# A change to a kernel

A Trainium2 kernel in raw Bass. Each change is traced through the code before it is run; then its result is given, and at the end why.

## The inputs

The reference program's inputs, by name, type and shape:

~~~text
x: float32 [8, 128, 512]
ctx_4096: float32 [8, 128, 512]
pos_BxS2: int32 [8, 128]
mask_BxSxS2_ik0: int32 [8, 128, 128]
L0_xattn_Wq: float32 [512, 4096]
L0_xattn_Wk: float32 [512, 1024]
L0_xattn_Wv: float32 [512, 1024]
L0_xattn_Wo: float32 [4096, 512]
L0_ffn_router_w: float32 [512, 16]
L0_ffn_router_b: float32 [16]
L0_ffn_router_bias: float32 [16]
L0_ffn_ew1: float32 [16, 512, 128]
L0_ffn_eb1: float32 [16, 128]
L0_ffn_ew2: float32 [16, 512, 128]
L0_ffn_eb2: float32 [16, 128]
L0_ffn_ew3: float32 [16, 128, 512]
L0_ffn_eb3: float32 [16, 512]
L0_ffn_sw1: float32 [512, 256]
L0_ffn_sb1: float32 [256]
L0_ffn_sw2: float32 [512, 256]
L0_ffn_sb2: float32 [256]
L0_ffn_sw3: float32 [256, 512]
L0_ffn_sb3: float32 [512]
~~~

## The kernel

This version passes the check below. Parts that the changes do not touch are left out, as marked.

~~~python
from contextlib import ExitStack
import numpy as np
import concourse.bass as bass
from concourse import mybir
from concourse.alu_op_type import AluOpType as ALU
ACT = mybir.ActivationFunctionType
AX_X = mybir.AxisListType.X
F32 = mybir.dt.float32
F32R = mybir.dt.float32r
I32 = mybir.dt.int32
P = 128
B = 8
E = 512
C = E // P
T = B * P
NH = 32
G = 8
J = NH // G
HALF = T // 2
TPH = B // 2
MAX_POS = 512
PC = MAX_POS // P
THETA = 10000.0
NE = 16
NX = NE + 2
RG = 4
EPG = NE // RG
SCALE = 1.0 / float(np.sqrt(np.float32(P)))
MASKED = -1.0e9
HUGE = 3.0e38
EPS = 1e-5
OUT_OF_REACH = 1.0e30
MAGIC = float(0x5F3759DF)
EARLY, LATE = range(2)
HALF1 = [("K", 1, 0, 0, EARLY), ("Q", 1, 0, 0, LATE), ("Q", 1, 1, 1, EARLY), ("Q", 1, 2, 1, LATE),
         ("Q", 1, 3, 2, EARLY), ("VT", 1, 0, 2, LATE), ("V", 1, 0, 3, LATE)]
HALF0 = [("K", 0, 0, 4, EARLY), ("Q", 0, 0, 5, EARLY), ("Q", 0, 1, 5, LATE), ("Q", 0, 2, 6, EARLY),
         ("Q", 0, 3, 7, LATE), ("VT", 0, 0, 8, LATE), ("V", 0, 0, 9, LATE)]
NP0 = len(HALF0)
PROJECTIONS = HALF1 + HALF0
NP = len(PROJECTIONS)
STEPS = B + 2
PROLOGUE_Q = list(range(NP0 + 1, NP0 + 1 + J))
PROLOGUE_V = list(range(NP0 + 1 + J, NP))
STAGED = range(2 * TPH, 3 * TPH)
STATS_STEP, NORM_STEP, TURN_STEP, INNER_STEP = 5, 6, 7, 8
D2 = P // 2
WEIGHTS = ["k", "q0", "q1", "q2", "q3", "v"]
SPLIT_STEP = [1, 2, 2, 3, 4, 5]
NW = len(WEIGHTS)
def is_roped(p):
    return p[0] in ("Q", "K")
NR0 = sum(map(is_roped, HALF0))
NR = sum(map(is_roped, PROJECTIONS))
def weight_of(kind, j):
    return WEIGHTS.index({"Q": f"q{j}", "K": "k", "VT": "v"}[kind])
def made_before(g, n):
    return g * NP + NP0 + n
def roped_before(g, n):
    return g * NR + NR0 + sum(map(is_roped, PROJECTIONS[:n]))
def made_in(s, when, last):
    return [n for n in range(NP0 if last else NP) if PROJECTIONS[n][3:] == (s, when)]
def place(kind, h, j=0):
    return next(n for n, p in enumerate(PROJECTIONS) if p[:3] == (kind, h, j))
def build(nc, x, ctx_in, pos, mask, wq, wkv, wo, rw, rb, rbias, w12, w3, b3, rope, iota, ident_in, out):
    with ExitStack() as stack:
        def sb(name, shape, dt=F32):
            return stack.enter_context(nc.sbuf_tensor(f"sb_{name}", shape, dt))
        def sem(name):
            return stack.enter_context(nc.semaphore(f"s_{name}"))
        bank = [stack.enter_context(nc.psum_tensor(f"bank{i}_ps", [P, 512], F32)) for i in range(8)]
# ... lines 72 to 74 left out
        ctx_hi = sb("ctx_hi", [P, C, T], F32R)
        ctx_lo = sb("ctx_lo", [P, C, T], F32R)
# ... lines 77 to 93 left out
        capped = sb("capped", [P, 2, J, P])
        probs = sb("probs", [P, 2, J, P])
# ... lines 96 to 104 left out
        ident = sb("ident", [P, P])
        iota_t = sb("iota_t", [P, PC])
        stats = sb("stats", [P, B, 6])
        mean_var = sb("mean_var", [P, B, 2])
        var_eps = sb("var_eps", [P, B])
        minus_half = sb("minus_half", [P, B])
        rstd = sb("rstd", [P, B])
        tmp8 = sb("tmp8", [P, B])
        rw_hi = sb("rw_hi", [P, C, NE], F32R)
        rw_lo = sb("rw_lo", [P, C, NE], F32R)
        def normed(b):
            return q_t[:, b % TPH, b // TPH * HALF:(b // TPH + 1) * HALF]
# ... lines 117 to 124 left out
        after = wkv_raw[:, :, :, :].rearrange("p a c n -> p (a c n)")
# ... lines 126 to 138 left out
        logits_t = cos_t[0:NE, :]
        gates_t = sin_t[0:NE + 1, :]
        b3_sb = v_t[0:NE + 1, :]
        ew_raw, ew_hi, ew_lo = wq_raw, wq_hi, wq_lo
        ew3_both = wo_raw[:, :, :].rearrange("p j e -> p (j e)")
        tab_hi, tab_lo = (w[:, 1, :, :] for w in (wkv_hi, wkv_lo))
        staging = probs[:, :, :, :].rearrange("p a j n -> p a (j n)")
        beats = r2.rearrange("p b (i k) -> p b i k", i=RG)
        ties = r3.rearrange("p b (i k) -> p b i k", i=RG)
        x_loaded = [sem(f"x_loaded{h}") for h in range(2)]
        ctx_loaded = [sem(f"ctx_loaded{h}") for h in range(2)]
        pos_loaded = sem("pos_loaded")
        mask_loaded = sem("mask_loaded")
# ... lines 152 to 157 left out
        cast_done = sem("cast_done")
        chain = sem("chain")
        normed_ready = sem("normed_ready")
# ... lines 161 to 168 left out
        trig_ready = sem("trig_ready")
# ... lines 170 to 191 left out
        stats_ready = sem("stats_ready")
        logits_ready = sem("logits_ready")
        logits_copied = sem("logits_copied")
        logits_turned = sem("logits_turned")
# ... lines 196 to 198 left out
        gates_ready = sem("gates_ready")
# ... lines 200 to 202 left out
        staged = sem("staged")
        staged_split = sem("staged_split")
        rstd_ready = sem("rstd_ready")
# ... lines 206 to 216 left out
        h2_ready = sem("h2_ready")
        silu_done = sem("silu_done")
        h_done = sem("h_done")
        h_hi_done = sem("h_hi_done")
        h_split = sem("h_split")
        y_ready = sem("y_ready")
        y_added = sem("y_added")
        stored = sem("stored")
        def half(h):
            return slice(h * HALF, (h + 1) * HALF)
        def tile_cols(b):
            return slice(b * P, (b + 1) * P)
        def turn_bank(n):
            if n < 2 * B:
                return bank[4 + n % 4]
            return bank[n % 2 if n < 2 * B + TPH else 2 + n % 2]
        def split_before(n):
            return n if n < STAGED[0] else n - len(STAGED)
        def ew_slot(e):
            return 2 if isinstance(e, int) and e == 1 else 0
        def ew3_raw(e):
            first = (E + 2) * at_start(e, 1)
            return ew3_both[:, first:first + E + 2]
        def ew3_half(w, e):
            return w[:, int(at_start(e, 1)), :, :].rearrange("p c n -> p (c n)")
        def inner_before(e, h):
            if at_start(e, 0) and h == 1:
                return 2
            if at_start(e, 1) and h == 0:
                return 1
            return e * 2 + h
        def at_start(g, n):
            return isinstance(g, int) and g == n
        def in_step(s):
            return s < B, 1 <= s <= B, 2 <= s <= B + 1
        block = stack.enter_context(nc.Block())
        @block.sync
        def _(sp):
# ... lines 255 to 258 left out
            sp.dma_start(acc[:, halves[0], :], x[:, halves[0], :]).then_inc(x_loaded[0], 16)
            sp.dma_start(ident[:], ident_in).then_inc(consts_loaded, 16)
            sp.dma_start(ctx_raw, ctx_in[:, halves[0], :]).then_inc(ctx_loaded[0], 16)
            sp.dma_start(wkv_raw[:], wkv[0]).then_inc(wqkv_loaded, 16)
# ... lines 263 to 297 left out
        def _(pe):
            def product(out_ap, st_hi, st_lo, mv_hi, mv_lo, first, last):
                pe.matmul(out_ap, st_lo, mv_hi, start=first, stop=False)
                pe.matmul(out_ap, st_hi, mv_lo, start=False, stop=False)
                return pe.matmul(out_ap, st_hi, mv_hi, start=False, stop=last)
            def project(n, g):
                kind, h, j = PROJECTIONS[n][:3]
                of = g + 1 - h
                dst = bank[(NP0 + n) % 2]
                if not (isinstance(g, int) and made_before(g, n) < 2):
                    pe.wait_ge(proj_read, made_before(g, n) - 1)
                if kind == "V":
                    pe.wait_ge(proj_read, made_before(g, place("VT", h)) + 1)
                    for i in range(TPH):
                        ins = pe.transpose(dst[:, tile_cols(i)], v_t[:, tile_cols(i)], ident[:, :])
                    ins.then_inc(proj_ready, 1)
                    return
                if h == 0:
                    pe.wait_ge(wqkv_split, of * NW + weight_of(kind, j) + 1)
                elif at_start(g, 0) and kind == "K":
                    pe.wait_ge(staged_split, len(STAGED))
                elif at_start(g, 0) and kind == "Q" and j == 0:
                    pe.wait_ge(turned_split, split_before(2 * B))
                w_hi, w_lo = (wq_hi, wq_lo) if kind == "Q" else (wkv_hi, wkv_lo)
                slot = {"Q": j, "K": 0, "VT": 1}[kind]
                m_hi, m_lo = (act_hi, act_lo) if kind == "Q" else (ctx_hi, ctx_lo)
                for c in range(C):
                    ins = product(dst[:, :], w_hi[:, slot, c, :], w_lo[:, slot, c, :],
                                  m_hi[:, c, half(h)], m_lo[:, c, half(h)], c == 0, c == C - 1)
                ins.then_inc(proj_ready, 1)
            def turn_tile(src, n):
                earlier_tile = n - (TPH if n < 2 * B else 2)
                if n in range(TPH, 2 * B) or n - 2 * B in (2, 3, 6, 7):
                    if earlier_tile in STAGED:
                        pe.wait_ge(staged, earlier_tile - STAGED[0] + 1)
                    else:
                        pe.wait_ge(turned_split, split_before(earlier_tile) + 1)
                for c in range(C):
                    ins = pe.transpose(turn_bank(n)[:, tile_cols(c)], src[:, c * P:(c + 1) * P], ident[:, :])
                ins.then_inc(turned, 1)
            def expert_inner(e, h, a):
                if a == 0:
                    if h == 0:
                        pe.wait_ge(ew_split, e * 2 + 2)
                    if not at_start(e, 0):
                        pe.wait_ge(h_done, inner_before(e - 1, h) + 1)
                for c in range(C):
                    ins = product(bank[2 * h + a][:, :], ew_hi[:, ew_slot(e) + a, c, :], ew_lo[:, ew_slot(e) + a, c, :],
                                  act_hi[:, c, half(h)], act_lo[:, c, half(h)], c == 0, c == C - 1)
                ins.then_inc((h1_ready, h2_ready)[a], 1)
            def expert_out(e, b, biases=False):
                if b == 0:
                    pe.wait_ge(ew3_split, e + 1)
                if b % TPH == 0:
                    pe.wait_ge(h_split, inner_before(e, b // TPH) + 1)
                if not (at_start(e, 0) and b < 4):
                    pe.wait_ge(y_added, e * B + b - 3)
                dst = bank[4 + b % 4][:, :]
                if biases:
                    pe.matmul(dst, gates_t[:, tile_cols(b)], b3_sb, start=True, stop=False)
                product(dst, h_hi[:, b // TPH, tile_cols(b % TPH)], h_lo[:, b // TPH, tile_cols(b % TPH)],
                        ew3_half(wkv_hi, e), ew3_half(wkv_lo, e), not biases, True).then_inc(y_ready, 1)
            def router(h):
                for c in range(C):
                    ins = product(bank[h][0:NE, :], rw_hi[:, c, :], rw_lo[:, c, :], act_hi[:, c, half(h)],
                                  act_lo[:, c, half(h)], c == 0, c == C - 1)
                ins.then_inc(logits_ready, 1)
            def attend(g, last):
                for s in range(STEPS):
                    a, t, w = in_step(s)
                    if a:
                        if s in (0, TPH):
                            pe.wait_ge(roped, roped_before(g, 0 if s == 0 else NP0))
                        if not (isinstance(g, int) and g == 0 and s < 2):
                            pe.wait_ge(scores_capped, g * B + s - 1)
# ... lines 373 to 402 left out
                    if t:
                        b = s - 1
                        if b in (0, TPH):
                            pe.wait_ge(proj_read, made_before(g, 0 if b == 0 else NP0))
                        pe.wait_ge(probs_split, g * B + b + 1)
                        product(bank[5][:, :], v_hi[:, b, :], v_lo[:, b, :], probs_hi[:, :], probs_lo[:, :],
                                True, True).then_inc(o_ready, 1)
                    for n in made_in(s, LATE, last):
                        project(n, g)
                    if last and s == INNER_STEP:
                        expert_inner(0, 0, 1)
            def cos_sin(h):
                for c in range(PC):
                    n = h * PC + c
                    pe.wait_ge(hot_ready, n + 1)
                    pe.matmul(bank[2 + h][:, :], tab_lo[:, c, :], one_hot[n % 4], start=(c == 0), stop=False)
                    pe.matmul(bank[2 + h][:, :], tab_hi[:, c, :], one_hot[n % 4],
                              start=False, stop=(c == PC - 1)).then_inc(hot_used, 1)
            pe.wait_ge(tab_split, 1)
            cos_sin(0)
            pe.wait_ge(consts_loaded, 16)
            pe.wait_ge(ctx_loaded[0], 16)
            for b in range(TPH):
                turn_tile(ctx_raw[:, b, :], b)
            for b in range(TPH):
                pe.wait_ge(normed_ready, b + 1)
                turn_tile(normed(b), TPH + b)
            cos_sin(1)
            pe.wait_ge(turned_split, TPH)
            project(NP0, -1)
            pe.wait_ge(turned_split, 2 * TPH)
            project(PROLOGUE_Q[0], -1)
            pe.wait_ge(ctx_loaded[1], 16)
            for b in range(TPH):
                turn_tile(ctx_raw2[:, b, :], STAGED[b])
            for n in PROLOGUE_Q[1:] + PROLOGUE_V[:1]:
# ... lines 439 to 442 left out
            project(PROLOGUE_V[1], -1)
            pe.wait_ge(trig_ready, 8)
            attend(0, False)
            with pe.Fori(1, G - 1) as g:
# ... lines 447 to 458 left out
            pe.wait_ge(rw_split, 1)
            pe.wait_ge(h_done, 2)
            router(0)
            pe.wait_ge(turned_split, split_before(3 * B))
            for a in range(2):
                expert_inner(0, 1, a)
            router(1)
            pe.wait_ge(logits_copied, 2)
            for b in range(B):
                ins = pe.transpose(bank[0][:, b * NE:(b + 1) * NE], logits_t[:, tile_cols(b)], ident[0:NE, 0:NE])
            ins.then_inc(logits_turned, 1)
            for b in range(TPH, B):
                expert_out(0, b)
            for a in range(2):
                expert_inner(1, 1, a)
            for b in range(B):
                expert_out(1, b)
            pe.wait_ge(gates_ready, 1)
            for i in range(B):
                ins = pe.transpose(bank[i // TPH][0:NE + 1, tile_cols(i % TPH)], gates[:, i, 1:NX], ident[:, :])
            ins.then_inc(gates_turned, 1)
            pe.wait_ge(gates_copied, 2)
            def expert(e, biases=False):
                for h in range(2):
                    for a in range(2):
                        expert_inner(e, h, a)
                for b in range(B):
                    expert_out(e, b, biases)
            with pe.Fori(2, NX - 1) as e:
                expert(e)
            pe.wait_ge(b3_loaded, 16)
            expert(NX - 1, True)
        @block.scalar
        def _(act):
            def turn_hi(n, dst):
                act.wait_ge(turned, n + 1)
                nc.scalar.copy(dst, turn_bank(n)[:, :].rearrange("p (c t) -> p c t", c=C)).then_inc(turned_hi, 1)
            def split_qkv(i, g):
                w = WEIGHTS[i]
                if w[0] == "q":
                    src, dst = wq_raw[:, int(w[1])], wq_hi[:, int(w[1])]
                else:
                    src, dst = wkv_raw[:, "kv".index(w)], wkv_hi[:, "kv".index(w)]
                if isinstance(g, int) and g == 0:
                    if i == 0:
                        act.wait_ge(wqkv_loaded, 16)
                    if WEIGHTS[i] == "v":
                        act.wait_ge(hot_used, 2 * PC)
                    if i == 1:
                        act.wait_ge(wq0_loaded, 16)
                else:
                    if i == 0:
                        act.wait_ge(wqkv_loaded, g * 32 + 16)
                    kind = {"q": "Q", "k": "K", "v": "VT"}[w[0]]
                    act.wait_ge(proj_ready, made_before(g - 1, place(kind, 1, int(w[1]) if w[0] == "q" else 0)) + 1)
                nc.scalar.copy(dst, src).then_inc(wqkv_hi, 1)
            def split_wo(j, g):
                if j == 0:
                    act.wait_ge(wo_loaded, g * 16 + 16)
                    if not (isinstance(g, int) and g == 0):
                        act.wait_ge(out_ready, g * B)
                nc.scalar.copy(wo_hi[:, j, :], wo_raw[:, j, :]).then_inc(wo_hi_done, 1)
            def project_hi(n, g):
                kind, h, j = PROJECTIONS[n][:3]
                if kind == "V":
                    act.wait_ge(proj_ready, made_before(g, n) + 1)
                    nc.scalar.copy(v_hi[:, h * TPH:(h + 1) * TPH, :],
                                   bank[(NP0 + n) % 2][:, :].rearrange("p (b d) -> p b d", d=P)).then_inc(proj_hi, 1)
            def expert_w(e):
                if at_start(e, 0):
                    act.wait_ge(ew0_loaded, 16)
                else:
                    act.wait_ge(ew_loaded, e * 16)
                if isinstance(e, int) and e < 2:
                    act.wait_ge(proj_ready, G * NP)
                else:
                    act.wait_ge(h2_ready, e * 2)
                for a in range(ew_slot(e), ew_slot(e) + 2):
                    nc.scalar.copy(ew_hi[:, a], ew_raw[:, a]).then_inc(ew_hi_done, 1)
            def expert_w3(e):
                if at_start(e, 0):
                    act.wait_ge(ew30_loaded, 16)
                else:
                    act.wait_ge(ew3_loaded, e * 16)
                if not (isinstance(e, int) and e < 2):
                    act.wait_ge(y_ready, e * B)
                nc.scalar.copy(ew3_half(wkv_hi, e), ew3_raw(e)[:, 0:E]).then_inc(ew3_hi_done, 1)
            def expert_inner(e, h):
                n = inner_before(e, h)
                act.wait_ge(h1_ready, n + 1)
                nc.scalar.activation(silu_t[:, h, :], bank[2 * h][:, :], ACT.Silu,
                                     bias=ew3_raw(e)[:, E:E + 1], scale=1.0).then_inc(silu_done, 1)
                act.wait_ge(h_done, n + 1)
                if at_start(e, 1) and h == 0:
                    act.wait_ge(y_ready, TPH)
                nc.scalar.copy(h_hi[:, h, :], h_t[:, h, :]).then_inc(h_hi_done, 1)
            def logits_out(h):
                act.wait_ge(logits_ready, h + 1)
                nc.scalar.copy(logits_t[:, half(h)], bank[h][0:NE, :]).then_inc(logits_copied, 1)
            def attend(g, last, first=False):
                for s in range(STEPS):
                    a, t, w = in_step(s)
                    if t:
                        act.wait_ge(probs_turned, g * B + s)
                        nc.scalar.copy(probs_hi[:, :], bank[4][:, :]).then_inc(probs_hi_done, 1)
                    if last and s == TURN_STEP:
                        for b in range(TPH):
# ... lines 566 to 589 left out
                    if last and s == INNER_STEP:
                        expert_inner(0, 0)
            def cos_sin(h):
                act.wait_ge(hot_used, (h + 1) * PC)
                nc.scalar.copy(cos_t[0:D2, half(h)], bank[2 + h][0:D2, :]).then_inc(trig_ready, 1)
                nc.scalar.copy(cos_t[D2:P, half(h)], bank[2 + h][0:D2, :]).then_inc(trig_ready, 1)
                nc.scalar.copy(sin_t[0:D2, half(h)], bank[2 + h][D2:P, :]).then_inc(trig_ready, 1)
                nc.scalar.mul(sin_t[D2:P, half(h)], bank[2 + h][D2:P, :], -1.0).then_inc(trig_ready, 1)
            act.wait_ge(rope_loaded, 16)
            nc.scalar.copy(tab_hi, rope_tab).then_inc(tab_hi_done, 1)
            for b in range(TPH):
                turn_hi(b, ctx_hi[:, :, tile_cols(b)])
            split_qkv(0, 0)
            for b in range(TPH):
                turn_hi(TPH + b, act_hi[:, :, tile_cols(b)])
            cos_sin(0)
            for i in range(1, NW - 1):
                split_qkv(i, 0)
            cos_sin(1)
            split_qkv(NW - 1, 0)
            for i, n in enumerate(STAGED):
                turn_hi(n, ctx_hi[:, :, tile_cols(TPH + i)])
                if i >= 2:
                    act.wait_ge(staged_split, i - 1)
                nc.scalar.copy(staging[:, i % 2, :], turn_bank(n)[:, :]).then_inc(staged, 1)
            for b in range(TPH):
                turn_hi(3 * TPH + b, act_hi[:, :, tile_cols(TPH + b)])
            project_hi(NP - 1, -1)
            for j in range(J):
                split_wo(j, 0)
            attend(0, False, True)
# ... lines 621 to 625 left out
                turn_hi(2 * B + b, act_hi[:, :, tile_cols(b)])
            logits_out(0)
            expert_inner(0, 1)
            logits_out(1)
            act.wait_ge(route_max, 1)
            nc.scalar.activation(r2, r1, ACT.Exp).then_inc(route_exp, 1)
            expert_inner(1, 1)
            expert_w(2)
            act.wait_ge(gates_turned, 1)
            for h in range(2):
                nc.scalar.copy(gates_t[:, half(h)], bank[h][0:NE + 1, :]).then_inc(gates_copied, 1)
            def expert(e):
                expert_w3(e)
                for h in range(2):
                    expert_inner(e, h)
            with act.Fori(2, NX - 1) as e:
                expert(e)
                expert_w(e + 1)
            expert(NX - 1)
        @block.gpsimd
        def _(pool):
            def low(dst, raw, hi):
                return nc.gpsimd.tensor_tensor(dst, raw, hi.bitcast(F32), ALU.subtract)
            count = [0]
            def link(ins):
                count[0] += 1
                ins.then_inc(pool_chain, 1)
                pool.wait_ge(pool_chain, count[0])
            def invert_std(h, tiles):
                cols = slice(h * TPH, (h + 1) * TPH)
                y, v, m, t = rstd[:, cols], var_eps[:, cols], minus_half[:, cols], tmp8[:, cols]
                pool.wait_ge(stats_ready, 2 * tiles)
                link(nc.gpsimd.tensor_scalar(v, mean_var[:, cols, 1], EPS, None, ALU.add))
                link(nc.gpsimd.tensor_scalar(y.bitcast(I32), v.bitcast(I32), -0.5, MAGIC, ALU.mult, ALU.add))
                link(nc.gpsimd.tensor_scalar(m, v, -0.5, None, ALU.mult))
                for i in range(3):
                    link(nc.gpsimd.tensor_tensor(t, y, y, ALU.mult))
                    link(nc.gpsimd.tensor_tensor(t, t, m, ALU.mult))
                    link(nc.gpsimd.tensor_scalar(t, t, 1.5, None, ALU.add))
                    ins = nc.gpsimd.tensor_tensor(y, y, t, ALU.mult)
                    if i < 2:
                        link(ins)
                ins.then_inc(rstd_ready, 1)
            def split_qkv(i, g):
                w = WEIGHTS[i]
                pool.wait_ge(wqkv_hi, g * NW + i + 1)
                if w[0] == "q":
                    j = int(w[1])
                    ins = low(wq_lo[:, j], wq_raw[:, j], wq_hi[:, j])
                else:
                    a = "kv".index(w)
                    ins = low(wkv_lo[:, a], wkv_raw[:, a], wkv_hi[:, a])
                ins.then_inc(wqkv_split, 1)
            def split_wo(j, g):
                pool.wait_ge(wo_hi_done, g * J + j + 1)
                low(wo_lo[:, j, :], wo_raw[:, j, :], wo_hi[:, j, :]).then_inc(wo_split, 1)
            def rotate(n, g):
                kind, h, j = PROJECTIONS[n][:3]
                if not is_roped(PROJECTIONS[n]):
                    return
                part = roped_before(0, n) % 2
                pool.wait_ge(proj_read, made_before(g, n) + 1)
                dst = q_t[:, j, half(h)] if kind == "Q" else k_t[:, half(h)]
                nc.gpsimd.tensor_tensor(dst, rope_a[:, part, :], rope_b[:, part, :], ALU.add).then_inc(roped, 1)
            def attend(g, last, first=False):
                for s in range(STEPS):
                    if s > 0:
                        for n in made_in(s - 1, LATE, last):
                            rotate(n, g)
                    if s == 0 and not first:
                        for j in range(J):
                            split_wo(j, g)
                    if not last:
                        for i in range(NW):
                            if SPLIT_STEP[i] == s:
                                split_qkv(i, g + 1)
                    for n in made_in(s, EARLY, last):
                        rotate(n, g)
                    if last and s in (5, 6):
                        expert_w(s - 5)
                    if last and s == STATS_STEP:
                        invert_std(0, B + TPH)
                    if last and s in (7, 8):
                        expert_w3(s - 7)
            def expert_w(e):
                for a in range(2):
                    pool.wait_ge(ew_hi_done, e * 2 + a + 1)
                    b = ew_slot(e) + a
                    low(ew_lo[:, b], ew_raw[:, b], ew_hi[:, b]).then_inc(ew_split, 1)
            def expert_w3(e):
                pool.wait_ge(ew3_hi_done, e + 1)
                low(ew3_half(wkv_lo, e), ew3_raw(e)[:, 0:E], ew3_half(wkv_hi, e)).then_inc(ew3_split, 1)
            pool.wait_ge(tab_hi_done, 1)
            low(tab_lo, rope_tab, tab_hi).then_inc(tab_split, 1)
            invert_std(0, TPH)
            for i in range(3):
                split_qkv(i, 0)
            rotate(NP0, -1)
            for i in range(3, 5):
                split_qkv(i, 0)
            rotate(PROLOGUE_Q[0], -1)
            split_qkv(5, 0)
            for i, n in enumerate(STAGED):
                if i < 3:
                    rotate(PROLOGUE_Q[1 + i], -1)
                if i == 3:
                    invert_std(1, B)
                pool.wait_ge(staged, i + 1)
                low(ctx_lo[:, :, tile_cols(TPH + i)], staging[:, i % 2, :].rearrange("p (c t) -> p c t", c=C),
                    ctx_hi[:, :, tile_cols(TPH + i)]).then_inc(staged_split, 1)
            for j in range(J):
                split_wo(j, 0)
            attend(0, False, True)
            with pool.Fori(1, G - 1) as g:
                attend(g, False)
            attend(G - 1, True)
            pool.wait_ge(router_loaded, 48)
            nc.gpsimd.memset(gates[:, :, :], 1.0).then_inc(order_ready, 1)
            for e in range(NE):
                nc.gpsimd.memset(firsts[:, e:e + 1], float(NE - e)).then_inc(order_ready, 1)
            for i in range(RG):
                for k in range(RG):
                    nc.gpsimd.memset(earlier[:, i, k:k + 1], float(k < i)).then_inc(order_ready, 1)
            invert_std(1, 2 * B)
            with pool.Fori(2, NX) as e:
                expert_w(e)
                expert_w3(e)
        @block.vector
        def _(dve):
            count = [0]
            def link(ins):
                count[0] += 1
                ins.then_inc(chain, 1)
                dve.wait_ge(chain, count[0])
            def tile_stats(b, done):
                nc.vector.bn_stats(stats[:, b, :], acc[:, b, :]).then_inc(stats_ready, 1)
                dve.wait_ge(stats_ready, 2 * done + 1)
                nc.vector.bn_aggr(mean_var[:, b, :], stats[:, b, :]).then_inc(stats_ready, 1)
            def normalise(h, n):
                dve.wait_ge(rstd_ready, n)
                for b in range(h * TPH, (h + 1) * TPH):
                    nc.vector.tensor_scalar(normed(b), acc[:, b, :], mean_var[:, b, 0:1], rstd[:, b:b + 1],
                                            ALU.subtract, ALU.mult).then_inc(normed_ready, 1)
            def turn_lo(n, hi, lo):
                dve.wait_ge(turned_hi, n + 1)
                nc.vector.tensor_tensor(lo, turn_bank(n)[:, :].rearrange("p (c t) -> p c t", c=C), hi.bitcast(F32),
                                        ALU.subtract).then_inc(turned_split, 1)
            def project_out(n, g):
                kind, h, j = PROJECTIONS[n][:3]
                dve.wait_ge(proj_ready, made_before(g, n) + 1)
                src = bank[(NP0 + n) % 2]
                if kind == "VT":
                    nc.vector.tensor_copy(v_t[:, :], src[:, :]).then_inc(proj_read, 1)
                elif kind == "V":
                    dve.wait_ge(proj_hi, g * 2 + 3 - h)
                    tiles = slice(h * TPH, (h + 1) * TPH)
                    nc.vector.tensor_tensor(v_lo[:, tiles, :], src[:, :].rearrange("p (b d) -> p b d", d=P),
                                            v_hi[:, tiles, :].bitcast(F32), ALU.subtract).then_inc(proj_read, 1)
                else:
                    r = roped_before(0, n) % 2
                    if not (isinstance(g, int) and roped_before(g, n) < 2):
                        dve.wait_ge(roped, roped_before(g, n) - 1)
                    nc.vector.tensor_tensor(rope_a[:, r, :], src[:, :], cos_t[:, half(h)], ALU.mult)
                    nc.vector.tensor_tensor(rope_b[D2:P, r, :], src[0:D2, :], sin_t[0:D2, half(h)], ALU.mult)
                    nc.vector.tensor_tensor(rope_b[0:D2, r, :], src[D2:P, :], sin_t[D2:P, half(h)],
                                            ALU.mult).then_inc(proj_read, 1)
            def attend(g, last):
                for s in range(STEPS):
# ... lines 794 to 822 left out
                    if w:
                        b = s - 2
                        dve.wait_ge(out_ready, g * B + b + 1)
                        nc.vector.tensor_tensor(acc[:, b, :], acc[:, b, :], bank[6 + b % 2][:, :],
                                                ALU.add).then_inc(out_added, 1)
                    if t:
                        dve.wait_ge(o_hi_done, g * B + s)
# ... lines 830 to 835 left out
                        for n in made_in(s, LATE, last):
                            project_out(n, g)
                    if last and s == NORM_STEP:
                        normalise(0, 3)
                    if last and s == INNER_STEP:
                        expert_inner(0, 0)
            def expert_inner(e, h):
                n = inner_before(e, h)
                dve.wait_ge(h2_ready, n + 1)
                dve.wait_ge(silu_done, n + 1)
                nc.vector.scalar_tensor_tensor(out=h_t[:, h, :], in0=bank[2 * h + 1][:, :],
                                               scalar=ew3_raw(e)[:, E + 1:E + 2], in1=silu_t[:, h, :],
                                               op0=ALU.add, op1=ALU.mult).then_inc(h_done, 1)
                dve.wait_ge(h_hi_done, n + 1)
                nc.vector.tensor_tensor(h_lo[:, h, :], h_t[:, h, :], h_hi[:, h, :].bitcast(F32),
                                        ALU.subtract).then_inc(h_split, 1)
            def expert_added(e, tiles):
                for b in tiles:
                    dve.wait_ge(y_ready, e * B + b + 1)
                    nc.vector.scalar_tensor_tensor(out=acc[:, b, :], in0=bank[4 + b % 4][:, :],
                                                   scalar=gates[:, b, bass.ds(e, 1)], in1=acc[:, b, :],
                                                   op0=ALU.mult, op1=ALU.add).then_inc(y_added, 1)
            def hot(n):
                if n >= len(one_hot):
                    dve.wait_ge(hot_used, n - len(one_hot) + 1)
                nc.vector.tensor_scalar(one_hot[n % len(one_hot)], pos_f[:, half(n // PC)],
                                        iota_t[:, n % PC:n % PC + 1], None, ALU.is_equal).then_inc(hot_ready, 1)
            dve.wait_ge(pos_loaded, 32)
            nc.vector.tensor_copy(pos_f, pos_i).then_inc(cast_done, 1)
            dve.wait_ge(cast_done, 1)
            for n in range(PC):
                hot(n)
            dve.wait_ge(x_loaded[0], 16)
            for b in range(TPH):
                tile_stats(b, b)
            for n in range(PC, 2 * PC):
                hot(n)
            normalise(0, 1)
            for b in range(TPH):
                turn_lo(b, ctx_hi[:, :, tile_cols(b)], ctx_lo[:, :, tile_cols(b)])
            dve.wait_ge(mask_loaded, 16)
            nc.vector.tensor_scalar(cap[:, :, :], mask_i, 0.0, -HUGE, ALU.is_equal, ALU.mult).then_inc(cast_done, 1)
            for b in range(TPH):
                turn_lo(TPH + b, act_hi[:, :, tile_cols(b)], act_lo[:, :, tile_cols(b)])
            dve.wait_ge(cast_done, 2)
            nc.vector.tensor_scalar(cap[:, :, :], cap[:, :, :], HUGE, MASKED, ALU.add, ALU.add).then_inc(cast_done, 1)
            dve.wait_ge(trig_ready, 4)
            project_out(NP0, -1)
            dve.wait_ge(x_loaded[1], 16)
            for b in range(TPH, B):
                tile_stats(b, b)
                if b < B - 1:
                    project_out(PROLOGUE_Q[b - TPH], -1)
            project_out(PROLOGUE_Q[-1], -1)
            project_out(PROLOGUE_V[0], -1)
            normalise(1, 2)
            for b in range(TPH):
                turn_lo(3 * TPH + b, act_hi[:, :, tile_cols(TPH + b)], act_lo[:, :, tile_cols(TPH + b)])
            project_out(PROLOGUE_V[1], -1)
            dve.wait_ge(trig_ready, 8)
            dve.wait_ge(cast_done, 3)
            attend(0, False)
            with dve.Fori(1, G - 1) as g:
# ... lines 899 to 910 left out
            def over(ap, n):
                return ap.unsqueeze(2).to_broadcast([P, B, n])
            dve.wait_ge(logits_turned, 1)
            logits = bank[0][:, 0:B * NE].rearrange("p (b e) -> p b e", e=NE)
            bias_b = rb_sb.unsqueeze(1).to_broadcast([P, B, NE])
            nc.vector.tensor_tensor(r3, logits, bias_b, ALU.add).then_inc(logits_read, 1)
            dve.wait_ge(logits_read, 1)
            link(nc.vector.tensor_reduce(s8, r3, AX_X, ALU.max))
# ... lines 919 to 929 left out
            link(nc.vector.tensor_tensor(ties, ties, earlier.unsqueeze(1).to_broadcast([P, B, RG, RG]), ALU.mult))
            link(nc.vector.tensor_tensor(beats, of_k, of_i, ALU.is_gt))
            link(nc.vector.tensor_tensor(beats, beats, ties, ALU.add))
            link(nc.vector.reduce_sum(keep, beats, AX_X))
            link(nc.vector.tensor_scalar(keep, keep, 1.5, None, ALU.is_lt))
            expert_added(0, range(TPH, B))
            keep_e = keep[:, :, :].unsqueeze(3).to_broadcast([P, B, RG, EPG])
            def v4_of(r):
                return r.rearrange("p b (g e) -> p b g e", e=EPG)
            link(nc.vector.tensor_tensor(v4_of(r3), v4_of(r1), keep_e, ALU.mult))
            link(nc.vector.tensor_scalar(keep, keep, 1.0, OUT_OF_REACH, ALU.subtract, ALU.mult))
            link(nc.vector.tensor_tensor(v4_of(r3), v4_of(r3), keep_e, ALU.add))
            for k in range(2):
# ... lines 943 to 947 left out
                if k == 0:
                    link(nc.vector.tensor_copy(r4, r2))
                    link(nc.vector.scalar_tensor_tensor(out=r3, in0=r2, scalar=-HUGE, in1=r3, op0=ALU.mult, op1=ALU.add))
                else:
                    link(nc.vector.tensor_tensor(r4, r4, r2, ALU.add))
            nc.vector.tensor_tensor(gates[:, :, 1:NE + 1], r1, r4, ALU.mult).then_inc(gates_ready, 1)
            expert_inner(1, 1)
            expert_added(1, range(B))
            with dve.Fori(2, NX) as e:
                expert_inner(e, 0)
                expert_inner(e, 1)
                expert_added(e, range(B))
def _rope_table():
    inv = (np.float32(1.0) / np.power(np.float32(THETA), np.arange(0, P, 2, dtype=np.float32) / np.float32(P))).astype(np.float32)
    f = np.arange(MAX_POS, dtype=np.float32)[:, None] * inv[None, :]
    tab = np.concatenate([np.cos(f), np.sin(f)], 1).astype(np.float32)
    return np.ascontiguousarray(tab.reshape(PC, P, P).transpose(1, 0, 2))
def kernel(x, ctx_4096, pos_BxS2, mask_BxSxS2_ik0, L0_xattn_Wq, L0_xattn_Wk, L0_xattn_Wv, L0_xattn_Wo,
# ... lines 966 to 970 left out
    def around(routed, shared):
        return np.concatenate([shared[:1], routed, shared[1:]])
# ... lines 973 to 999 left out
    for name, value in arrays.items():
        arrays[name] = value = np.ascontiguousarray(value)
        args.append(nc.dram_tensor(name, value.shape, mybir.dt.from_np(value.dtype), kind="ExternalInput").ap())
    args.append(nc.dram_tensor("out", (P, B, E), F32, kind="ExternalOutput").ap())
# ... lines 1004 to 1007 left out
~~~

## The check

Each version is built for the chip and then run in the instruction-level simulator with its race detector on. The run must end, and the outputs must be finite and agree with the reference within bounds. A version can fail by a data race, a semaphore race, a deadlock, NaN or inf, wrong values, a read of memory that it has not written, or a refusal by the build. The simulator fills memory that was never written with NaN and refuses most reads of bytes that still belong to an earlier tile.

## Change 1, to the kernel above

~~~diff
--- before.py
+++ after.py
@@ -32,9 +32,9 @@
 OUT_OF_REACH = 1.0e30
 MAGIC = float(0x5F3759DF)
 EARLY, LATE = range(2)
-HALF1 = [("K", 1, 0, 0, EARLY), ("Q", 1, 0, 0, LATE), ("Q", 1, 1, 1, EARLY), ("Q", 1, 2, 1, LATE),
-         ("Q", 1, 3, 2, EARLY), ("VT", 1, 0, 2, LATE), ("V", 1, 0, 3, LATE)]
-HALF0 = [("K", 0, 0, 4, EARLY), ("Q", 0, 0, 5, EARLY), ("Q", 0, 1, 5, LATE), ("Q", 0, 2, 6, EARLY),
+HALF1 = [("K", 1, 0, 0, EARLY), ("Q", 1, 0, 0, LATE), ("Q", 1, 1, 1, EARLY), ("Q", 1, 2, 2, EARLY),
+         ("Q", 1, 3, 3, EARLY), ("VT", 1, 0, 3, LATE), ("V", 1, 0, 4, EARLY)]
+HALF0 = [("K", 0, 0, 4, LATE), ("Q", 0, 0, 5, EARLY), ("Q", 0, 1, 6, EARLY), ("Q", 0, 2, 7, EARLY),
          ("Q", 0, 3, 7, LATE), ("VT", 0, 0, 8, LATE), ("V", 0, 0, 9, LATE)]
 NP0 = len(HALF0)
 PROJECTIONS = HALF1 + HALF0
@@ -46,7 +46,7 @@
 STATS_STEP, NORM_STEP, TURN_STEP, INNER_STEP = 5, 6, 7, 8
 D2 = P // 2
 WEIGHTS = ["k", "q0", "q1", "q2", "q3", "v"]
-SPLIT_STEP = [1, 2, 2, 3, 4, 5]
+SPLIT_STEP = [1, 2, 3, 4, 5, 6]
 NW = len(WEIGHTS)
 def is_roped(p):
     return p[0] in ("Q", "K")
@@ -142,7 +142,7 @@
         ew_raw, ew_hi, ew_lo = wq_raw, wq_hi, wq_lo
         ew3_both = wo_raw[:, :, :].rearrange("p j e -> p (j e)")
         tab_hi, tab_lo = (w[:, 1, :, :] for w in (wkv_hi, wkv_lo))
-        staging = probs[:, :, :, :].rearrange("p a j n -> p a (j n)")
+        staging = [t[:, i, :, :].rearrange("p j n -> p (j n)") for t in (probs, capped) for i in range(2)]
         beats = r2.rearrange("p b (i k) -> p b i k", i=RG)
         ties = r3.rearrange("p b (i k) -> p b i k", i=RG)
         x_loaded = [sem(f"x_loaded{h}") for h in range(2)]
@@ -245,6 +245,20 @@
             if at_start(e, 1) and h == 0:
                 return 1
             return e * 2 + h
+        def invert_std(engine, link, h):
+            cols = slice(h * TPH, (h + 1) * TPH)
+            y, v, m, t = rstd[:, cols], var_eps[:, cols], minus_half[:, cols], tmp8[:, cols]
+            link(engine.tensor_scalar(v, mean_var[:, cols, 1], EPS, None, ALU.add))
+            link(engine.tensor_scalar(y.bitcast(I32), v.bitcast(I32), -0.5, MAGIC, ALU.mult, ALU.add))
+            link(engine.tensor_scalar(m, v, -0.5, None, ALU.mult))
+            for i in range(3):
+                link(engine.tensor_tensor(t, y, y, ALU.mult))
+                link(engine.tensor_tensor(t, t, m, ALU.mult))
+                link(engine.tensor_scalar(t, t, 1.5, None, ALU.add))
+                ins = engine.tensor_tensor(y, y, t, ALU.mult)
+                if i < 2:
+                    link(ins)
+            ins.then_inc(rstd_ready, 1)
         def at_start(g, n):
             return isinstance(g, int) and g == n
         def in_step(s):
@@ -362,6 +376,11 @@
                     ins = product(bank[h][0:NE, :], rw_hi[:, c, :], rw_lo[:, c, :], act_hi[:, c, half(h)],
                                   act_lo[:, c, half(h)], c == 0, c == C - 1)
                 ins.then_inc(logits_ready, 1)
+            def turn_logits():
+                pe.wait_ge(logits_copied, 2)
+                for b in range(B):
+                    ins = pe.transpose(bank[0][:, b * NE:(b + 1) * NE], logits_t[:, tile_cols(b)], ident[0:NE, 0:NE])
+                ins.then_inc(logits_turned, 1)
             def attend(g, last):
                 for s in range(STEPS):
                     a, t, w = in_step(s)
@@ -424,12 +443,12 @@
             pe.wait_ge(ctx_loaded[0], 16)
             for b in range(TPH):
                 turn_tile(ctx_raw[:, b, :], b)
-            for b in range(TPH):
-                pe.wait_ge(normed_ready, b + 1)
-                turn_tile(normed(b), TPH + b)
             cos_sin(1)
             pe.wait_ge(turned_split, TPH)
             project(NP0, -1)
+            for b in range(TPH):
+                pe.wait_ge(normed_ready, b + 1)
+                turn_tile(normed(b), TPH + b)
             pe.wait_ge(turned_split, 2 * TPH)
             project(PROLOGUE_Q[0], -1)
             pe.wait_ge(ctx_loaded[1], 16)
@@ -463,20 +482,27 @@
             for a in range(2):
                 expert_inner(0, 1, a)
             router(1)
-            pe.wait_ge(logits_copied, 2)
-            for b in range(B):
-                ins = pe.transpose(bank[0][:, b * NE:(b + 1) * NE], logits_t[:, tile_cols(b)], ident[0:NE, 0:NE])
-            ins.then_inc(logits_turned, 1)
             for b in range(TPH, B):
                 expert_out(0, b)
+                if b == TPH + 1:
+                    turn_logits()
             for a in range(2):
                 expert_inner(1, 1, a)
-            for b in range(B):
+            for b in range(TPH):
                 expert_out(1, b)
+            for a in range(2):
+                expert_inner(2, 0, a)
+            for b in range(TPH, B):
+                expert_out(1, b)
+            for a in range(2):
+                expert_inner(2, 1, a)
             pe.wait_ge(gates_ready, 1)
+            pe.wait_ge(h_done, inner_before(2, 0) + 1)
             for i in range(B):
                 ins = pe.transpose(bank[i // TPH][0:NE + 1, tile_cols(i % TPH)], gates[:, i, 1:NX], ident[:, :])
             ins.then_inc(gates_turned, 1)
+            for b in range(B):
+                expert_out(2, b)
             pe.wait_ge(gates_copied, 2)
             def expert(e, biases=False):
                 for h in range(2):
@@ -484,7 +510,7 @@
                         expert_inner(e, h, a)
                 for b in range(B):
                     expert_out(e, b, biases)
-            with pe.Fori(2, NX - 1) as e:
+            with pe.Fori(3, NX - 1) as e:
                 expert(e)
             pe.wait_ge(b3_loaded, 16)
             expert(NX - 1, True)
@@ -531,6 +557,8 @@
                     act.wait_ge(ew_loaded, e * 16)
                 if isinstance(e, int) and e < 2:
                     act.wait_ge(proj_ready, G * NP)
+                elif at_start(e, 2):
+                    act.wait_ge(h2_ready, inner_before(0, 1) + 1)
                 else:
                     act.wait_ge(h2_ready, e * 2)
                 for a in range(ew_slot(e), ew_slot(e) + 2):
@@ -540,7 +568,9 @@
                     act.wait_ge(ew30_loaded, 16)
                 else:
                     act.wait_ge(ew3_loaded, e * 16)
-                if not (isinstance(e, int) and e < 2):
+                if at_start(e, 2):
+                    act.wait_ge(y_ready, B)
+                elif not (isinstance(e, int) and e < 2):
                     act.wait_ge(y_ready, e * B)
                 nc.scalar.copy(ew3_half(wkv_hi, e), ew3_raw(e)[:, 0:E]).then_inc(ew3_hi_done, 1)
             def expert_inner(e, h):
@@ -549,8 +579,8 @@
                 nc.scalar.activation(silu_t[:, h, :], bank[2 * h][:, :], ACT.Silu,
                                      bias=ew3_raw(e)[:, E:E + 1], scale=1.0).then_inc(silu_done, 1)
                 act.wait_ge(h_done, n + 1)
-                if at_start(e, 1) and h == 0:
-                    act.wait_ge(y_ready, TPH)
+                if isinstance(e, int) and e in (1, 2) and h == 0:
+                    act.wait_ge(y_ready, (e - 1) * B + TPH)
                 nc.scalar.copy(h_hi[:, h, :], h_t[:, h, :]).then_inc(h_hi_done, 1)
             def logits_out(h):
                 act.wait_ge(logits_ready, h + 1)
@@ -600,18 +630,18 @@
             for b in range(TPH):
                 turn_hi(b, ctx_hi[:, :, tile_cols(b)])
             split_qkv(0, 0)
+            cos_sin(0)
             for b in range(TPH):
                 turn_hi(TPH + b, act_hi[:, :, tile_cols(b)])
-            cos_sin(0)
             for i in range(1, NW - 1):
                 split_qkv(i, 0)
             cos_sin(1)
             split_qkv(NW - 1, 0)
             for i, n in enumerate(STAGED):
                 turn_hi(n, ctx_hi[:, :, tile_cols(TPH + i)])
-                if i >= 2:
-                    act.wait_ge(staged_split, i - 1)
-                nc.scalar.copy(staging[:, i % 2, :], turn_bank(n)[:, :]).then_inc(staged, 1)
+                if i == 2:
+                    act.wait_ge(cast_done, 1)
+                nc.scalar.copy(staging[i], turn_bank(n)[:, :]).then_inc(staged, 1)
             for b in range(TPH):
                 turn_hi(3 * TPH + b, act_hi[:, :, tile_cols(TPH + b)])
             project_hi(NP - 1, -1)
@@ -629,16 +659,20 @@
             logits_out(1)
             act.wait_ge(route_max, 1)
             nc.scalar.activation(r2, r1, ACT.Exp).then_inc(route_exp, 1)
+            expert_w(2)
             expert_inner(1, 1)
-            expert_w(2)
+            expert_w3(2)
+            expert_inner(2, 0)
+            expert_inner(2, 1)
             act.wait_ge(gates_turned, 1)
             for h in range(2):
                 nc.scalar.copy(gates_t[:, half(h)], bank[h][0:NE + 1, :]).then_inc(gates_copied, 1)
+            expert_w(3)
             def expert(e):
                 expert_w3(e)
                 for h in range(2):
                     expert_inner(e, h)
-            with act.Fori(2, NX - 1) as e:
+            with act.Fori(3, NX - 1) as e:
                 expert(e)
                 expert_w(e + 1)
             expert(NX - 1)
@@ -651,21 +685,6 @@
                 count[0] += 1
                 ins.then_inc(pool_chain, 1)
                 pool.wait_ge(pool_chain, count[0])
-            def invert_std(h, tiles):
-                cols = slice(h * TPH, (h + 1) * TPH)
-                y, v, m, t = rstd[:, cols], var_eps[:, cols], minus_half[:, cols], tmp8[:, cols]
-                pool.wait_ge(stats_ready, 2 * tiles)
-                link(nc.gpsimd.tensor_scalar(v, mean_var[:, cols, 1], EPS, None, ALU.add))
-                link(nc.gpsimd.tensor_scalar(y.bitcast(I32), v.bitcast(I32), -0.5, MAGIC, ALU.mult, ALU.add))
-                link(nc.gpsimd.tensor_scalar(m, v, -0.5, None, ALU.mult))
-                for i in range(3):
-                    link(nc.gpsimd.tensor_tensor(t, y, y, ALU.mult))
-                    link(nc.gpsimd.tensor_tensor(t, t, m, ALU.mult))
-                    link(nc.gpsimd.tensor_scalar(t, t, 1.5, None, ALU.add))
-                    ins = nc.gpsimd.tensor_tensor(y, y, t, ALU.mult)
-                    if i < 2:
-                        link(ins)
-                ins.then_inc(rstd_ready, 1)
             def split_qkv(i, g):
                 w = WEIGHTS[i]
                 pool.wait_ge(wqkv_hi, g * NW + i + 1)
@@ -704,7 +723,8 @@
                     if last and s in (5, 6):
                         expert_w(s - 5)
                     if last and s == STATS_STEP:
-                        invert_std(0, B + TPH)
+                        pool.wait_ge(stats_ready, 2 * (B + TPH))
+                        invert_std(nc.gpsimd, link, 0)
                     if last and s in (7, 8):
                         expert_w3(s - 7)
             def expert_w(e):
@@ -717,7 +737,8 @@
                 low(ew3_half(wkv_lo, e), ew3_raw(e)[:, 0:E], ew3_half(wkv_hi, e)).then_inc(ew3_split, 1)
             pool.wait_ge(tab_hi_done, 1)
             low(tab_lo, rope_tab, tab_hi).then_inc(tab_split, 1)
-            invert_std(0, TPH)
+            pool.wait_ge(stats_ready, 2 * TPH)
+            invert_std(nc.gpsimd, link, 0)
             for i in range(3):
                 split_qkv(i, 0)
             rotate(NP0, -1)
@@ -726,13 +747,11 @@
             rotate(PROLOGUE_Q[0], -1)
             split_qkv(5, 0)
             for i, n in enumerate(STAGED):
+                pool.wait_ge(staged, i + 1)
+                low(ctx_lo[:, :, tile_cols(TPH + i)], staging[i].rearrange("p (c t) -> p c t", c=C),
+                    ctx_hi[:, :, tile_cols(TPH + i)]).then_inc(staged_split, 1)
                 if i < 3:
                     rotate(PROLOGUE_Q[1 + i], -1)
-                if i == 3:
-                    invert_std(1, B)
-                pool.wait_ge(staged, i + 1)
-                low(ctx_lo[:, :, tile_cols(TPH + i)], staging[:, i % 2, :].rearrange("p (c t) -> p c t", c=C),
-                    ctx_hi[:, :, tile_cols(TPH + i)]).then_inc(staged_split, 1)
             for j in range(J):
                 split_wo(j, 0)
             attend(0, False, True)
@@ -746,7 +765,8 @@
             for i in range(RG):
                 for k in range(RG):
                     nc.gpsimd.memset(earlier[:, i, k:k + 1], float(k < i)).then_inc(order_ready, 1)
-            invert_std(1, 2 * B)
+            pool.wait_ge(stats_ready, 4 * B)
+            invert_std(nc.gpsimd, link, 1)
             with pool.Fori(2, NX) as e:
                 expert_w(e)
                 expert_w3(e)
@@ -839,13 +859,15 @@
                         normalise(0, 3)
                     if last and s == INNER_STEP:
                         expert_inner(0, 0)
-            def expert_inner(e, h):
+            def expert_inner(e, h, first_tile=False):
                 n = inner_before(e, h)
                 dve.wait_ge(h2_ready, n + 1)
                 dve.wait_ge(silu_done, n + 1)
                 nc.vector.scalar_tensor_tensor(out=h_t[:, h, :], in0=bank[2 * h + 1][:, :],
                                                scalar=ew3_raw(e)[:, E + 1:E + 2], in1=silu_t[:, h, :],
                                                op0=ALU.add, op1=ALU.mult).then_inc(h_done, 1)
+                if h == 1 and first_tile:
+                    expert_added(e, [0])
                 dve.wait_ge(h_hi_done, n + 1)
                 nc.vector.tensor_tensor(h_lo[:, h, :], h_t[:, h, :], h_hi[:, h, :].bitcast(F32),
                                         ALU.subtract).then_inc(h_split, 1)
@@ -870,25 +892,27 @@
                 tile_stats(b, b)
             for n in range(PC, 2 * PC):
                 hot(n)
+            for b in range(TPH):
+                turn_lo(b, ctx_hi[:, :, tile_cols(b)], ctx_lo[:, :, tile_cols(b)])
             normalise(0, 1)
-            for b in range(TPH):
-                turn_lo(b, ctx_hi[:, :, tile_cols(b)], ctx_lo[:, :, tile_cols(b)])
             dve.wait_ge(mask_loaded, 16)
             nc.vector.tensor_scalar(cap[:, :, :], mask_i, 0.0, -HUGE, ALU.is_equal, ALU.mult).then_inc(cast_done, 1)
+            dve.wait_ge(trig_ready, 4)
+            dve.wait_ge(cast_done, 2)
+            project_out(NP0, -1)
             for b in range(TPH):
                 turn_lo(TPH + b, act_hi[:, :, tile_cols(b)], act_lo[:, :, tile_cols(b)])
-            dve.wait_ge(cast_done, 2)
             nc.vector.tensor_scalar(cap[:, :, :], cap[:, :, :], HUGE, MASKED, ALU.add, ALU.add).then_inc(cast_done, 1)
-            dve.wait_ge(trig_ready, 4)
-            project_out(NP0, -1)
             dve.wait_ge(x_loaded[1], 16)
             for b in range(TPH, B):
                 tile_stats(b, b)
-                if b < B - 1:
-                    project_out(PROLOGUE_Q[b - TPH], -1)
-            project_out(PROLOGUE_Q[-1], -1)
+            project_out(PROLOGUE_Q[0], -1)
+            dve.wait_ge(stats_ready, 2 * B)
+            invert_std(nc.vector, link, 1)
+            for n in PROLOGUE_Q[1:]:
+                project_out(n, -1)
+            normalise(1, 2)
             project_out(PROLOGUE_V[0], -1)
-            normalise(1, 2)
             for b in range(TPH):
                 turn_lo(3 * TPH + b, act_hi[:, :, tile_cols(TPH + b)], act_lo[:, :, tile_cols(TPH + b)])
             project_out(PROLOGUE_V[1], -1)
@@ -933,6 +957,7 @@
             link(nc.vector.reduce_sum(keep, beats, AX_X))
             link(nc.vector.tensor_scalar(keep, keep, 1.5, None, ALU.is_lt))
             expert_added(0, range(TPH, B))
+            expert_inner(1, 1)
             keep_e = keep[:, :, :].unsqueeze(3).to_broadcast([P, B, RG, EPG])
             def v4_of(r):
                 return r.rearrange("p b (g e) -> p b g e", e=EPG)
@@ -951,12 +976,16 @@
                 else:
                     link(nc.vector.tensor_tensor(r4, r4, r2, ALU.add))
             nc.vector.tensor_tensor(gates[:, :, 1:NE + 1], r1, r4, ALU.mult).then_inc(gates_ready, 1)
-            expert_inner(1, 1)
-            expert_added(1, range(B))
-            with dve.Fori(2, NX) as e:
+            dve.wait_ge(gates_ready, 1)
+            expert_added(1, range(TPH))
+            expert_inner(2, 0)
+            expert_added(1, range(TPH, B))
+            expert_inner(2, 1, True)
+            expert_added(2, range(1, B))
+            with dve.Fori(3, NX) as e:
                 expert_inner(e, 0)
-                expert_inner(e, 1)
-                expert_added(e, range(B))
+                expert_inner(e, 1, True)
+                expert_added(e, range(1, B))
 def _rope_table():
     inv = (np.float32(1.0) / np.power(np.float32(THETA), np.arange(0, P, 2, dtype=np.float32) / np.float32(P))).astype(np.float32)
     f = np.arange(MAX_POS, dtype=np.float32)[:, None] * inv[None, :]
~~~

### Trace

1. Hunks in diff order.
- HALF1/HALF0: steps of projections; V of half 1 becomes ("V",1,0,4,EARLY), K of half 0 becomes (4, LATE). SPLIT_STEP becomes [1..6].
- `staging`: four slices, probs[0], probs[1], capped[0], capped[1].
- `invert_std` is shared and takes an engine and a link.
- PE: `turn_logits` function; prologue order cos_sin(1), project(NP0), then normed tiles; tail with expert 2 unrolled, loop from 3.
- ACT: waits of expert_w(2), expert_w3(2), h_hi for e in (1,2); cos_sin(0) earlier; staged copies without `staged_split`; tail order.
- Pool: stats waits at the call; `low` before rotate; tile half 1 no longer inverted in the prologue.
- DVE: prologue reorder, invert_std(vector, link, 1), `first_tile`, tail reorder.

2. Do the new steps keep the order of PROJECTIONS? Half 1 runs 0E,0L,1E,2E,3E,3L,4E; half 0 runs 4L,5E,6E,7E,7L,8L,9L. This is monotone, so the counted semaphores keep their meaning. Scores at s=4 need all five half-1 ropes; the last, Q3, is at 3E. The product at s=5 waits `proj_read` for all seven; V is at 4E. k_t half 0 is rewritten after the 4L project, which follows the scores of s=0..3 on PE.

3. Weights: half 0 uses weights g+1. Splits at 1,2,3,4,5,6 (k,q0,q1,q2,q3,v) meet projections at 4L,5,6,7,7L,8L. The old weights are last read by half 1 at 0E,0L,1E,2E,3E,3L, each before its split. The steps are consistent.

4. V was LATE everywhere before. Does ACT's attend call `project_hi` for EARLY entries? Those lines (566 to 589) are left out. DVE's `dve.wait_ge(proj_hi, g * 2 + 3 - h)` would hang if not. The printed lines do not decide this.

5. Prologue, PE: cos_sin(1) needs hot_ready 5..8; DVE's hot(4..7) waits hot_used 1..4, supplied by cos_sin(0). project(NP0) waits turned_split 4 (DVE turn_lo 0..3, now ahead of normalise) and wqkv_split 1. Neither needs normed tiles. Tile 4 then waits normed_ready 1 and turned_split 1. DVE's project_out(NP0) needs trig_ready 4; ACT now runs cos_sin(0) before turn_hi(4). No cycle appears.

6. rope_a and rope_b are written before turn_lo(4): could earlier contents still be in use? Mask reading is closed by `dve.wait_ge(cast_done, 2)`, and hot's reading of pos_f precedes project(NP0), since cos_sin(1) on PE waits hot_ready 8 before it. Whether cos_t shares bytes with pos_f lies in left-out lines.

7. invert_std on DVE: stats_ready 16 is 2 per tile times 8 tiles, so the wait `2 * B` is right. Columns 4..7 are disjoint from Pool's 0..3. Each step is linked through `chain`, whose Python count continues into the routing. rstd_ready: Pool gives 1; DVE waits 1 before it gives 2; Pool's third waits stats_ready 24, and the fourth waits 4*B=32, the old 2*(2B). normalise(1,2) sees both. The operands are SBUF fp32/int32 views, the same as Pool used.

8. Pool order: low(0), rotate Q1, low(1), rotate Q2, low(2), rotate Q3, low(3). DVE for Q3 waits roped 3, given by rotate Q1 after low(0). low(0) needs only staged 1, and PE turns the STAGED tiles before projecting Q1. No cycle.

9. Staging in capped: who wrote it before, and who writes next? The copy i=2 waits cast_done 1. Tile 8 also waits turned_split 5, which lies after the mask cast on DVE. Next writer, assuming slot s%2: capped[0] at s=0 follows scores that wait roped 5; the fifth rotate comes after low(2), and each Q7 core takes Pool instructions in order. capped[1] at s=1 follows scores that PE issues after project K, whose `pe.wait_ge(staged_split, len(STAGED))` covers low(3). Closed as far as printed.

10. Tail, turn_logits after expert_out(0,5): expert_out(0,4) and (0,5) wait y_added 1 and 2, while DVE waits `logits_turned` before its printed additions. The first four additions are in unprinted code; if they come before that wait, there is no cycle. Bank 0's earlier readers are closed by logits_copied 2.

11. h counts: (0,0)=1, (1,0)=2, (0,1)=3, (1,1)=4, (2,0)=5, (2,1)=6. expert_inner(2,0) writes bank 0, where the logits lie. Could DVE still be reading them? expert_out(1,3) waits y_added 8, and DVE gives 8 only after expert_added(0, 4..7), which follows the logits reads. Banks 0 and 1 from (1,0) are closed by h_done 2.

12. expert_w(2): slot 0 was read by expert 0; h2_ready 3 is (0,1), the last. ew_split 6 follows through Pool. expert_w3(2): half slot 0 is free at y_ready 8, all of expert 0. Pool's order w(2), w3(2), w(3) equals ACT's new order. expert_w(3) waits h2_ready 6 = (2,1), and expert_w3(3) waits y_ready 24. Counts from 2 through 17 appear once each. The sync loads behind them are not printed.

13. h_hi[0] for e=2: `act.wait_ge(y_ready, (e - 1) * B + TPH)` gives 12, expert_out(1,0..3) finished. h_hi[1]: h1_ready 6 comes from PE after expert_out(1,7), and the Trainium skill's TensorE page says MATMULs complete in program order.

14. Liveness: ACT runs Exp, w(2), inner(1,1), w3(2), inner(2,0). DVE's inner(1,1) needs silu 4, which needs PE's (1,1) with h_done 3. DVE's inner(2,0) needs silu 5 and PE's (2,0), which stand behind those on ACT and PE; it also comes after inner(1,1) on DVE.

15. Gates: `dve.wait_ge(gates_ready, 1)` orders the write before expert_added(1). The transposes into banks 0 and 1 wait h_done 5, so (2,0) has been read. expert_inner(3,0) follows gates_copied 2. In the loop, expert_out(e,0) needs h_split of half 0 only, so the early tile 0 addition cannot stall the second half.

16. Weighing: the printed counts close in every place traced. The riskiest new access is PE's write to bank 0 in expert_inner(2,0), closed by y_added 8 in expert_out(1,3). The remaining doubt is liveness in unprinted lines: EARLY V on ACT, and the place of the first additions. The forecast is a pass, with a deadlock as the main alternative.

Verdict before the run: it passes the check (chance of passing: 70 in 100).

### Result

The version passed the check.

## Why change 1 passed

A near version failed with a data race:

~~~text
RaceCondition: Single-core race (core 0)
WRITE(sb_rope_b) without proper synchronization with prior op READ(sb_rope_b) which is DVE instruction #26, but this WRITE is only synchronized with DVE instructions through #21.
Prior Instruction I-3008 : DVE TensorScalarPtr wait:S[s_mask_loaded]>=16 out=[dt.float32@sb_cap_set:[[1024, 128], [1, 1024]]] in=[dt.int32@sb_rope_b_set:[[1024, 128], [1, 1024]], 0, -300000000000000000000000000000000000000] op0=AluOpType.is_equal reverse0=False op1=AluOpType.mult reverse1=False apply_transpose=False is_tensor_scalar_addr=False is_scalar_tensor_tensor=False is_tensor_tensor_scan=False negate_second_output=False  update:S[s_cast_done]++1
[cut]
~~~

From that version to this one:

~~~diff
--- before.py
+++ after.py
@@ -899,8 +899,8 @@
             nc.vector.tensor_scalar(cap[:, :, :], mask_i, 0.0, -HUGE, ALU.is_equal, ALU.mult).then_inc(cast_done, 1)
             dve.wait_ge(trig_ready, 4)
+            dve.wait_ge(cast_done, 2)
             project_out(NP0, -1)
             for b in range(TPH):
                 turn_lo(TPH + b, act_hi[:, :, tile_cols(b)], act_lo[:, :, tile_cols(b)])
-            dve.wait_ge(cast_done, 2)
             nc.vector.tensor_scalar(cap[:, :, :], cap[:, :, :], HUGE, MASKED, ALU.add, ALU.add).then_inc(cast_done, 1)
             dve.wait_ge(x_loaded[1], 16)
@@ -977,4 +977,5 @@
                     link(nc.vector.tensor_tensor(r4, r4, r2, ALU.add))
             nc.vector.tensor_tensor(gates[:, :, 1:NE + 1], r1, r4, ALU.mult).then_inc(gates_ready, 1)
+            dve.wait_ge(gates_ready, 1)
             expert_added(1, range(TPH))
             expert_inner(2, 0)
~~~

The easiest place to break was the DVE prologue. The mask cast reads `mask_i`, which the message shows to be `sb_rope_b` bytes viewed as int32, and `project_out(NP0, -1)` writes `rope_b`. In the passing kernel four `turn_lo` calls and `dve.wait_ge(cast_done, 2)` stood between the two. The change moves `project_out(NP0, -1)` up to just behind the cast, so the wait has to move with it. It does: `dve.wait_ge(cast_done, 2)` stands directly before `project_out(NP0, -1)`.

The near version had that wait after the `turn_lo` loop. Its run reports a WRITE of `sb_rope_b` against the READ by DVE instruction #26, the cast that waits on `s_mask_loaded`, with the write synchronized with DVE only through #21. The message names the read; the writing instruction is cut, but in the code it is `project_out(NP0, -1)`, and the first hunk of the near diff closes the pair.

The rule is that a later DVE instruction is not ordered behind an earlier DVE read by queue position; a wait or an explicit drain must do it. It comes from the message, read with the code. The VectorE page measures only a same-engine read-after-write; whether this write-after-read goes wrong on trn2 is not run.

The same near diff adds `dve.wait_ge(gates_ready, 1)`, which orders the `gates` write before `expert_added(1, range(TPH))` on the same engine; its omission alone is not run.

The trace in hindsight. Step 6 decided it: it asks about earlier contents of `rope_b` and closes the mask read by `dve.wait_ge(cast_done, 2)`, exactly the near version's fault. Step 15 closes the other line that differs. 

Step 16 names bank 0 in `expert_inner(2,0)` as riskiest; the near run shows the mask read was the nearer hazard. Steps 4, 6, 9, 10 and 12 rest partly on left-out lines. The pass settles, for the simulator, the doubts of step 4 (ACT and the EARLY `V`), step 6 (`cos_t` bytes), step 9 (the slot order in `capped`) and step 10 (the place of the first additions).

To carry over. When a producer on one engine is moved up past a wait, check which earlier read of the same bytes, under another name, that wait protected, and that the wait moves with it even when both instructions sit on the same engine.
